# A change to a kernel

A Trainium2 kernel in raw Bass. Each change is traced through the code before it is run; then its result is given, and at the end why.

## The inputs

From the reference program:

~~~python
kernel_name = 'mk_seq_preln_d2_jaxref_r8_30d22e'
~~~

The reference program's inputs, by name, type and shape:

~~~text
L0_attn_x: float32 [8, 512, 128]
L0_attn_W_pe: float32 [8, 62]
L0_attn_b_pe: float32 [62]
L0_attn_stt_energy: float32 [1, 16, 1, 31]
L0_attn_W_fc: float32 [128, 128]
L0_attn_gamma: float32 [128]
L0_attn_beta: float32 [128]
L0_ffn_w_gate: float32 [352, 128]
L0_ffn_w_up: float32 [352, 128]
L0_ffn_w_down: float32 [128, 352]
L1_attn_qkv_w: float32 [128, 384]
L1_attn_qkv_b: float32 [384]
L1_attn_qn_scale: float32 [8]
L1_attn_qn_bias: float32 [8]
L1_attn_kn_scale: float32 [8]
L1_attn_kn_bias: float32 [8]
L1_attn_ttt_gate: float32 [128, 512]
L1_attn_ttt_val: float32 [128, 512]
L1_attn_ttt_proj: float32 [512, 128]
L1_attn_proj_w: float32 [128, 128]
L1_attn_proj_b: float32 [128]
L1_ffn_Wg: float32 [128, 8]
L1_ffn_bg: float32 [8]
L1_ffn_W1: float32 [8, 128, 512]
L1_ffn_b1: float32 [8, 512]
L1_ffn_W2: float32 [8, 512, 128]
L1_ffn_b2: float32 [8, 128]
~~~

## The kernel

This version passes the check below. Parts that the changes do not touch are left out, as marked.

~~~python
from contextlib import ExitStack
import numpy as np
import concourse.bass as bass
from concourse import mybir
F32 = mybir.dt.float32
I32 = mybir.dt.int32
U32 = mybir.dt.uint32
ALU = mybir.AluOpType
ACT = mybir.ActivationFunctionType
AX = mybir.AxisListType
P = 128
STOP = 99
class Signal:
    def __init__(self, sem, unit, credit):
        self.sem, self.unit, self.credit = sem, unit, credit
    def at(self, count):
        return count * self.unit + self.credit * self.unit
    def again(self, total):
        return Signal(self.sem, self.unit, self.credit + total)
def build(nc, L0_attn_x, L0_attn_W_pe, L0_attn_b_pe, L0_attn_stt_energy, L0_attn_W_fc, L0_attn_gamma,
# ... lines 21 to 24 left out
    NB, L, D = L0_attn_x.shape
    T = NB * L
    NT = T // P
    TPB = L // P
    K = L0_attn_stt_energy.shape[-1]
    H = L0_attn_stt_energy.shape[1]
    HD = D // H
    HG = 4
    GP = HG * K
    NG = H // HG
    PAD = K - 1
    LN_EPS, GN_EPS = 1e-5, 1e-6
    with ExitStack() as ctx:
        def sb(name, *shape, dt=F32):
            return ctx.enter_context(nc.sbuf_tensor(name, list(shape), dt))
        def signal(name, unit=1, credit=0):
            s = Signal(ctx.enter_context(nc.semaphore(name)), unit, credit)
            if credit:
                credited.append(s)
            return s
        credited = []
        bank = [ctx.enter_context(nc.psum_tensor(f"bank{i}", [P, 512], F32)) for i in range(8)]
        X = sb("X", P, NT, D)
        XN = sb("XN", P, NT, D)
        ident = sb("ident", P, P)
# ... lines 50 to 52 left out
        w_dyn = sb("w_dyn", P, NG, P)
        w_gate = sb("w_gate", P, NG, P)
        w_pe = sb("w_pe", P, 2 * K)
# ... lines 56 to 58 left out
        stt = sb("stt", P, NG)
        w_fc = sb("w_fc", P, D)
        w_fcT = sb("w_fcT", P, D)
        gamma = sb("gamma", P, D)
        beta = sb("beta", P, D)
        stats = sb("stats", P, NT, 6)
        mean = sb("mean", P, NT)
        ve = sb("ve", P, NT)
        std = sb("std", P, NT)
        rs0 = sb("rs0", P, NT)
        rs1 = sb("rs1", P, NT)
# ... lines 70 to 75 stand in the diff
            v = arena[:, at:at + n]
            if dt is not None:
                v = v.bitcast(dt)
            if len(shape) == 1:
                return v
            names = "abcdef"[:len(shape)]
            return v.rearrange(f"p ({' '.join(names)}) -> p {' '.join(names)}",
                               **{n: s for n, s in zip(names[1:], shape[1:])})
        ci_dram = nc.dram_tensor("ci_scratch", (NB, D, L), F32, kind="Internal").ap()
        en_dram = nc.dram_tensor("energy_scratch", (NB, H * K, L), F32, kind="Internal").ap()
# ... lines 86 to 88 left out
        consts_in = signal("consts_in", 16)
# ... lines 90 to 94 left out
        ln = {k: signal(f"ln_{k}") for k in ("stats", "step", "ve", "std", "out")}
        fp4_step = signal("fp4_step")
        N_FIRST = H + 2 * HG + NG + 1
        block = ctx.enter_context(nc.Block())
        n_consts = [0]
# ... lines 100 to 110 left out
        prod_ready = signal("prod_ready", credit=2)
        energy_ready = signal("energy_ready", credit=2)
        energy_saved = [signal(f"energy_saved{s}", 16, credit=1) for s in range(2)]
        TC = P
# ... lines 115 to 118 left out
        NV, NPB = 4, 4
# ... lines 120 to 147 left out
        vk = list(range(NPOOL, K))
# ... lines 149 to 161 left out
            made_at.append((now, x))
        units = [x for _, x in sorted(made_at, key=lambda m: m[0]) if x is not vu[-1]] + [vu[-1]]
        cvT = view(0, 2, L)
# ... lines 165 to 171 stand in the diff
        FI = L0_ffn_w_gate.shape[0]
        FC = -(-FI // P)
        FP = FC * P
        QN = TPB * FI
        HB = view(0, NT, FI)
        o4 = NT * FI
        hq = view(o4, 2, TPB, FP)
        o4 += 2 * TPB * FP
        hqT = view(o4, 2, FP)
        o4 += 2 * FP
        xq = view(o4, 2, L)
        xqT = view(o4 + 2 * L, 2, L)
        o4 += 4 * L
# ... lines 185 to 192 stand in the diff
        wguT = sb("wguT", P, 2, FP)
        wdT = sb("wdT", P, FC, D)
        wn_zero = signal("wn_zero")
        wn_in = signal("wn_in", 16)
        wq_ready = signal("wq_ready")
        wqT_mm = signal("wqT_mm")
        wqT_ready = signal("wqT_ready")
# ... lines 200 to 249 left out
        q_scaled = signal("q_scaled")
        q_ready = signal("q_ready")
# ... lines 252 to 324 left out
        before = sb("before", P, P)
# ... lines 326 to 330 left out
        XR = [view(17000 + k * NT * RW, NT, RW) for k in range(TOPK)]
        xrT = view(17000 + TOPK * NT * RW, 2, L)
        o9 = 17000 + TOPK * NT * RW + 2 * L
        RS, RS_ONE_HOT = 14, 10
# ... lines 335 to 345 left out
        minus_half = sb("minus_half", P, TPB)
        gate_k = sb("gate_k", P, TOPK, NT)
        put_at = sb("put_at", P, NA, dt=U32)
# ... lines 349 to 358 stand in the diff
        filled = signal("filled", 16)
        scattered = signal("scattered", 16)
        o10 = 0
# ... lines 362 to 379 left out
        Y = view(17000, TOPK, NT, D)
        NQ = 4
        ex = {"b1s": rt["xT"].again(NB), "b1_mm": wfcT_mm.again(1), "b1": silu_ready.again(NT), "tr": hqT_mm.again(NT), "bT": hqT_ready.again(NT),
# ... lines 383 to 400 left out
        def layernorm_stats(dve, r, src, groups=NB, first=0):
            with dve.Fori(0, groups) as b:
                for j in range(TPB):
                    n = (b + first) * TPB + j
                    nc.vector.bn_stats(stats[:, bass.ds(n, 1), :], src[:, bass.ds(n, 1), :]).then_inc(ln["stats"].sem, ln["stats"].unit)
        def layernorm_rstd(dve, r, eps):
            dve.wait_ge(ln["stats"].sem, ln["stats"].at((r + 1) * NT))
# ... lines 408 to 410 left out
            v.tensor_tensor(rs0[:], mean_e, mean_o, ALU.add).then_inc(ln["step"].sem, ln["step"].unit)
            dve.wait_ge(ln["step"].sem, ln["step"].at(r * each + 1))
            v.tensor_tensor(rs1[:], mean_e, mean_o, ALU.subtract).then_inc(ln["step"].sem, ln["step"].unit)
            dve.wait_ge(ln["step"].sem, ln["step"].at(r * each + 2))
            v.tensor_tensor(rs2[:], m2_e, m2_o, ALU.add).then_inc(ln["step"].sem, ln["step"].unit)
            dve.wait_ge(ln["step"].sem, ln["step"].at(r * each + 3))
            v.scalar_tensor_tensor(rs3[:], rs1[:], 0.25, rs1[:], ALU.mult, ALU.mult).then_inc(ln["step"].sem, ln["step"].unit)
            dve.wait_ge(ln["step"].sem, ln["step"].at(r * each + 4))
            v.tensor_scalar(mean[:], rs0[:], 0.5, None, ALU.mult).then_inc(ln["step"].sem, ln["step"].unit)
            dve.wait_ge(ln["step"].sem, ln["step"].at(r * each + 5))
            v.scalar_tensor_tensor(rs1[:], rs2[:], 1.0 / D, rs3[:], ALU.mult, ALU.add).then_inc(ln["step"].sem, ln["step"].unit)
            dve.wait_ge(ln["step"].sem, ln["step"].at(r * each + 6))
            v.tensor_scalar(ve[:], rs1[:], eps, None, ALU.add).then_inc(ln["ve"].sem, ln["ve"].unit)
            dve.wait_ge(ln["std"].sem, ln["std"].at(r + 1))
            v.reciprocal(rs0[:], std[:]).then_inc(ln["step"].sem, ln["step"].unit)
            dve.wait_ge(ln["step"].sem, ln["step"].at(r * each + 7))
            v.tensor_tensor(rs1[:], rs0[:], rs0[:], ALU.mult).then_inc(ln["step"].sem, ln["step"].unit)
            dve.wait_ge(ln["step"].sem, ln["step"].at(r * each + 8))
            v.tensor_tensor(rs2[:], rs1[:], ve[:], ALU.mult).then_inc(ln["step"].sem, ln["step"].unit)
            dve.wait_ge(ln["step"].sem, ln["step"].at(r * each + 9))
            v.tensor_scalar(rs1[:], rs2[:], -0.5, 1.5, ALU.mult, ALU.add).then_inc(ln["step"].sem, ln["step"].unit)
# ... lines 432 to 437 stand in the diff
                nc.vector.tensor_scalar(
                    dst_of(j), src[:, bass.ds(n, 1), :], mean[:, bass.ds(n, 1)], rstd[:, bass.ds(n, 1)],
                    ALU.subtract, ALU.mult).then_inc(ln["out"].sem, ln["out"].unit)
        def layernorm_apply(dve, src, dst):
            with dve.Fori(0, NB) as b:
                layernorm_tiles(src, lambda j: dst[:, bass.ds(b * TPB + j, 1), :], b)
# ... lines 444 to 480 stand in the diff
            c, nb = shape
            small = [q_small[:, i, 0:c * nb].rearrange("p (c n) -> p c n", c=c) for i in (2 + s, 4 + s)]
            large = [q_tmp[:, i, 0:16 * c * nb].rearrange("p (c n k) -> p c n k", c=c, k=16) for i in (1 + s, 3 + s)]
            return small + large
        def round_scales(dve, k, s, src, shape):
            c, nb = shape
            over = list(src.shape)
            v, base = nc.vector, 9 + 4 * k
            am, iv = (q_small[:, i, 0:c * nb] for i in range(2))
            lo, sc, _, _ = round_parts(s, shape)
            v.tensor_reduce(am.rearrange("p (c n) -> p c n", c=c), src, AX.X, ALU.max, apply_absolute_value=True).then_inc(fp4_step.sem, fp4_step.unit)
            dve.wait_ge(fp4_step.sem, fp4_step.at(base + 1))
            v.tensor_scalar(q_small[:, 4 + s, 0:c * nb], am, 1.0 / 6.0, 1e-12, ALU.mult, ALU.max).then_inc(fp4_step.sem, fp4_step.unit)
            dve.wait_ge(fp4_step.sem, fp4_step.at(base + 2))
            v.reciprocal(iv, q_small[:, 4 + s, 0:c * nb]).then_inc(fp4_step.sem, fp4_step.unit)
            dve.wait_ge(fp4_step.sem, fp4_step.at(base + 3))
            v.tensor_scalar(q_small[:, 2 + s, 0:c * nb], iv, 1.0 - 2.0 ** -23, None, ALU.mult).then_inc(fp4_step.sem, fp4_step.unit)
        def round_divide(pool, k, s, src, shape):
            c, nb = shape
            pool.wait_ge(fp4_step.sem, fp4_step.at(9 + 4 * (k + 1)))
            pool.sem_inc(waited.sem, 1)
            lo, _, xn, _ = round_parts(s, shape)
            pool.tensor_tensor(out=xn, in0=src, in1=lo.unsqueeze(3).to_broadcast([P, c, nb, 16]), op=ALU.mult).then_inc(scaled_down.sem, scaled_down.unit)
        def round_levels(dve, k, s, shape):
            n = 16 * shape[0] * shape[1]
            v, base = nc.vector, 4 * k
            mg, xn, lv = q_tmp[:, 0, 0:n], q_tmp[:, 1 + s, 0:n], q_tmp[:, 3 + s, 0:n]
            dve.wait_ge(scaled_down.sem, scaled_down.at(k + 1))
            v.tensor_scalar(lv.bitcast(I32), xn.bitcast(I32), 0x7F800000, None, ALU.bitwise_and).then_inc(level_step.sem, level_step.unit)
# ... lines 510 to 515 left out
        X_SHAPE, H_SHAPE = (TPB, D // 16), (TPB, FI // 16)
# ... lines 517 to 529 left out
        def _(sp):
            x_v = L0_attn_x.rearrange("b (c p) d -> p (b c) d", p=P)
            for i in range(2):
                tiles = slice(i * NT // 2, (i + 1) * NT // 2)
# ... lines 534 to 633 left out
            sp.wait_ge(rt["put"].sem, rt["put"].at(NB + 1))
# ... lines 635 to 659 left out
            for q in range(NQ):
                sl = slice(q * NT // NQ, (q + 1) * NT // NQ)
# ... lines 662 to 664 left out
            for q in range(NQ):
                sp.wait_ge(out_lot.sem, out_lot.at(q + 1))
                sl = slice(q * NT // NQ, (q + 1) * NT // NQ)
# ... lines 668 to 670 left out
        def _(pool):
# ... lines 672 to 712 left out
            with pool.Fori(0, NB // 2) as i:
                for s in range(2):
                    b = 2 * i + s
                    pool.wait_ge(ln["out"].sem, ln["out"].at((b + 1) * TPB))
                    pool.wait_ge(ci_ready.sem, ci_ready.at(b + 1 - 2))
                    pool.tensor_copy(xs[:, s:s + 1, :], XNB[:, bass.ds(b, 1), :]).then_inc(xs_in.sem, xs_in.unit)
            pool.wait_ge(energy_ready.sem, energy_ready.at(NB * NG))
            for s in range(2):
                pool.wait_ge(energy_saved[s].sem, energy_saved[s].at(NB * NG // 2))
                pool.wait_ge(ci_saved[s].sem, ci_saved[s].at(NB // 2))
            pool.memset(cpad[:, :, 0:PAD], 0.0).then_inc(pad_zero.sem, pad_zero.unit)
            def soft(n):
                pool.wait_ge(e_max.sem, e_max.at(n + 1))
                pool.tensor_tensor(out=ew[:, n % 2], in0=ew[:, n % 2],
                                            in1=emax[:, n % 2:n % 2 + 1, :].to_broadcast([P, K, TC]), op=ALU.subtract).then_inc(e_sub.sem, e_sub.unit)
# ... lines 728 to 730 left out
            for n in range(NC2):
                pool.wait_ge(e_exp.sem, e_exp.at(n + 1))
                for x in units:
# ... lines 734 to 737 left out
                        soft(n + 1)
                    if pn >= NPB:
                        pool.wait_ge(summed_p.sem, summed_p.at(pn - NPB + 1))
# ... lines 741 to 746 stand in the diff
            pool.memset(hq[:, :, :, FI:], 0.0).then_inc(hq_zero.sem, hq_zero.unit)
            def x_quantized(g, s):
                pool.wait_ge(level_step.sem, level_step.at(4 * (g + 1)))
# ... lines 750 to 752 left out
                _, sc, _, lv = round_parts(s, X_SHAPE)
                pool.tensor_tensor(out=in_blocks(xq[:, s, :].rearrange("p (c d) -> p c d", c=TPB), TPB), in0=lv,
                                   in1=sc.unsqueeze(3).to_broadcast([P] + list(X_SHAPE) + [16]), op=ALU.mult).then_inc(xq_ready.sem, xq_ready.unit)
            def h_quantized(g, s):
# ... lines 757 to 760 left out
                _, sc, _, lv = round_parts(s, H_SHAPE)
                pool.tensor_tensor(out=in_blocks(hq[:, s, :, 0:FI], TPB), in0=lv,
                                   in1=sc.unsqueeze(3).to_broadcast([P] + list(H_SHAPE) + [16]), op=ALU.mult).then_inc(hq_ready.sem, hq_ready.unit)
            round_divide(pool, 0, 0, x_blocks(0), X_SHAPE)
            with pool.Fori(0, NB // 2 - 1) as i:
# ... lines 766 to 772 left out
            with pool.Fori(0, NB // 2 - 1) as i:
                for s in range(2):
                    round_divide(pool, NB + 2 * i + s + 1, 1 - s, h_blocks(2 * i + s + 1), H_SHAPE)
                    h_quantized(2 * i + s, s)
# ... lines 777 to 783 stand in the diff
                qv = QK[:, bass.ds(g * TPB, TPB), 0:D].rearrange("p c (h d) -> p c h d", d=HD)
                sh = [P, TPB, H, HD]
                pool.tensor_tensor(out=qv, in0=qv, in1=q_scale[:].unsqueeze(1).unsqueeze(1).to_broadcast(sh), op=ALU.mult).then_inc(q_scaled.sem, q_scaled.unit)
                pool.wait_ge(q_scaled.sem, q_scaled.at(g + 1))
                pool.wait_ge(kqT_mm.sem, kqT_mm.at(g + 1 - 2))
                pool.sem_inc(waited.sem, 1)
                pool.tensor_tensor(out=qS[:, s, :].rearrange("p (c h d) -> p c h d", c=TPB, d=HD), in0=qv,
                                              in1=q_bias[:].unsqueeze(1).unsqueeze(1).to_broadcast(sh), op=ALU.add).then_inc(q_ready.sem, q_ready.unit)
            by_pairs(pool, NB, q_affine)
            pool.wait_ge(yo_put[1].sem, yo_put[1].at(YO_FIRST))
            with pool.Fori(0, NB) as g:
                pool.tensor_tensor(out=X[:, bass.ds(g * TPB, TPB), :], in0=X[:, bass.ds(g * TPB, TPB), :],
                                               in1=b_proj[:].unsqueeze(1).to_broadcast([P, TPB, D]), op=ALU.add).then_inc(xb_ready.sem, xb_ready.unit)
            pool.tensor_scalar(aI[:], ident[:], NS_A, None, ALU.mult).then_inc(ns["ident"].sem, ns["ident"].unit)
            pool.wait_ge(ns["upd"].sem, ns["upd"].at(3 * STEPS))
            for k in range(TOPK):
                pool.iota(XR[k][:, :, D:].bitcast(I32), [[P, NT]], base=k * T, channel_multiplier=1).then_inc(ns["ident"].sem, ns["ident"].unit)
            pool.wait_ge(ns["ident"].sem, ns["ident"].at(1 + TOPK))
            def scatter(k, n):
                pool.indirect_dma_start(
                    out=buf_dram, out_offset=bass.IndirectOffsetOnAxis(ap=put_at[:, k * NT + n:k * NT + n + 1], axis=0),
                    in_=XR[k][:, n, :], in_offset=None, bounds_check=ROWS - 1, oob_is_err=False).then_inc(scattered.sem, scattered.unit)
            pool.wait_ge(filled.sem, filled.at(N_FILLED))
            for g in range(NB + 1):
# ... lines 808 to 810 left out
                if g:
                    pool.wait_ge(rt["put"].sem, rt["put"].at(g))
                    for j in range(TPB):
                        scatter(0, (g - 1) * TPB + j)
            pool.wait_ge(rt["put"].sem, rt["put"].at(NB + 1))
            pool.wait_ge(rt["copied"].sem, rt["copied"].at(NB))
            for n in range(NT):
                scatter(1, n)
            with pool.Fori(0, NE // 2) as i:
                for s in range(2):
                    for q in range(3):
                        pool.wait_ge(ex["y"].sem, ex["y"].at(6 * i + 3 * s + q + 1))
                        pool.sem_inc(waited.sem, 1)
                        b = (q + s) % 2
                        for j in range(4 * q, min(4 * q + 4, CT)):
                            r = P if j < CT - 1 else CL
                            pool.indirect_dma_start(
                                out=y_dram, out_offset=bass.IndirectOffsetOnAxis(ap=y_at[0:r, s, j:j + 1], axis=0),
                                in_=yo[0:r, b, j % 4, :], in_offset=None, bounds_check=TOPK * T - 1, oob_is_err=False).then_inc(yo_put[b].sem, yo_put[b].unit)
        @block.scalar
        def _(act):
            layernorm_root(act, 0)
            act.wait_ge(first_in.sem, first_in.at(N_FIRST))
            with act.Fori(0, NB // 2) as i:
                for s in range(2):
                    for g in range(NG):
                        n = NG * (2 * i + s) + g
                        act.wait_ge(gates.sem, gates.at(n + 1))
                        act.wait_ge(prod_ready.sem, prod_ready.at(n + 1 - 2))
                        nc.scalar.activation(sg[0:GP, g % 2, :], bank[4 + g % 2][0:GP, :], ACT.Sigmoid,
                                                          bias=b_gate[0:GP, :]).then_inc(sig_ready.sem, sig_ready.unit)
                        act.wait_ge(prod_ready.sem, prod_ready.at(n + 1))
                        act.wait_ge(energy_saved[g % 2].sem, energy_saved[g % 2].at((NG // 2) * (2 * i + s) + g // 2))
                        nc.scalar.activation(en[0:GP, g % 2, :], pr[0:GP, g % 2, :], ACT.Identity,
                                                             bias=stt[0:GP, g:g + 1]).then_inc(energy_ready.sem, energy_ready.unit)
            for n in range(NC2):
                act.wait_ge(e_sub.sem, e_sub.at(n + 1))
# ... lines 848 to 853 stand in the diff
                nc.scalar.activation(xqT[:, s, :], bank[s][:], ACT.Identity).then_inc(xqT_ready.sem, xqT_ready.unit)
                for j in range(TPB):
                    n = g * TPB + j
# ... lines 857 to 860 left out
            def down(g, s):
                for j in range(TPB):
# ... lines 863 to 865 left out
                    nc.scalar.activation(hqT[:, j % 2, :], bank[j % 2][:, 0:FP], ACT.Copy).then_inc(hqT_ready.sem, hqT_ready.unit)
            by_pairs(act, NB, down)
            layernorm_root(act, 3)
            def qkv(g, s):
# ... lines 870 to 873 left out
                nc.scalar.activation(SQ[:, bass.ds(g * TPB, TPB), :], QK[:, bass.ds(g * TPB, TPB), :], ACT.Square).then_inc(qk_squared.sem, qk_squared.unit)
# ... lines 875 to 928 left out
                    act.wait_ge(rt["mm"].sem, rt["mm"].at(g - 1))
                nc.scalar.activation(xrT[:, g % 2, :], bank[6][:], ACT.Identity).then_inc(rt["xT"].sem, rt["xT"].unit)
                nc.scalar.activation(XR[1][:, g * TPB:(g + 1) * TPB, 0:D], XR[0][:, g * TPB:(g + 1) * TPB, 0:D], ACT.Identity).then_inc(rt["copied"].sem, rt["copied"].unit)
# ... lines 932 to 942 left out
            act.wait_ge(rt["shifted"].sem, rt["shifted"].at(1))
            nc.scalar.activation(PR, LG, ACT.Exp).then_inc(rt["exp"].sem, rt["exp"].unit)
            act.wait_ge(ex["b1"].sem, ex["b1"].at(1))
            def expert(e, s):
# ... lines 947 to 949 left out
                for c in range(FCH):
                    for q, (at, w) in enumerate(QS):
                        z = (e * FCH + c) * 3 + q
                        act.wait_ge(ex["h_mm"].sem, ex["h_mm"].at(z + 1))
                        nc.scalar.activation(hE[:, c, at:at + w], bank[2 + q][:, 0:w], ACT.Gelu_apprx_tanh,
                                                           bias=b1_s[:, s, c:c + 1]).then_inc(ex["gelu"].sem, ex["gelu"].unit)
            by_pairs(act, NE, expert)
        @block.tensor
        def _(pe):
# ... lines 959 to 961 left out
            nc.tensor.transpose(bank[7][:, 0:P], w_fc[:], ident[:]).then_inc(wfcT_mm.sem, wfcT_mm.unit)
# ... lines 963 to 969 left out
            def energy_parts(b, s):
                pe.wait_ge(ci_ready.sem, ci_ready.at(b + 1))
                for g in range(NG):
                    n = NG * b + g
                    pe.wait_ge(prod_ready.sem, prod_ready.at(n + 1 - 2))
# ... lines 975 to 977 left out
            with pe.Fori(0, NB // 2 - 1) as i:
                for s in range(2):
                    running_sum(2 * i + s + 1, 1 - s)
                    energy_parts(2 * i + s, s)
# ... lines 982 to 991 stand in the diff
                    if x[0] == "p":
                        pn += 1
                        pe.wait_ge(pprod.sem, pprod.at(pn))
                        src = prodp[(pn - 1) % NPB]
                    else:
                        vn += 1
                        pe.wait_ge(vprod.sem, vprod.at(vn))
                        src = prodv[(vn - 1) % NV]
                    flat = src.rearrange("p d t -> p (d t)")
                    for hf in range(2):
                        m = nc.tensor.matmul(bank[2 * (n % 2) + hf][:], ident[:], flat[:, hf * 512:(hf + 1) * 512],
# ... lines 1003 to 1013 left out
            with pe.Fori(0, NB // 2) as i:
                for s in range(2):
                    b = 2 * i + s
                    pe.wait_ge(cvT_in[s].sem, cvT_in[s].at(i + 1))
                    pe.wait_ge(res_ready.sem, res_ready.at(b + 1 - 2))
                    for j in range(TPB):
# ... lines 1020 to 1030 stand in the diff
                pe.wait_ge(xq_ready.sem, xq_ready.at(g + 1))
                pe.wait_ge(xqT_ready.sem, xqT_ready.at(g + 1 - 2))
                for j in range(TPB):
                    m = nc.tensor.transpose(bank[s][:, j * P:(j + 1) * P], xq[:, s, j * P:(j + 1) * P], ident[:])
                m.then_inc(xqT_mm.sem, xqT_mm.unit)
            def gate_up(g, s, last=False):
                pe.wait_ge(xqT_ready.sem, xqT_ready.at(g + 1))
                for j in range(TPB):
# ... lines 1039 to 1043 left out
                    nc.tensor.matmul(bank[2 + j % 2][:, 0:FI], lhs, wguT[:, 0, 0:FI], start=True, stop=True)
                    nc.tensor.matmul(bank[4 + j % 2][:, 0:FI], lhs, wguT[:, 1, 0:FI], start=True, stop=True).then_inc(gu_mm.sem, gu_mm.unit)
# ... lines 1046 to 1050 left out
            def h_transposes(g, s, j):
# ... lines 1052 to 1054 left out
                for c in range(FC):
                    m = nc.tensor.transpose(bank[j % 2][:, c * P:(c + 1) * P], hq[:, s, j, c * P:(c + 1) * P], ident[:])
                m.then_inc(hqT_mm.sem, hqT_mm.unit)
            def down(g, s):
                h_transposes(g, s, 0)
                pe.wait_ge(x2_ready.sem, x2_ready.at(g + 1 - 2))
                for j in range(TPB):
# ... lines 1062 to 1065 left out
                    for c in range(FC):
                        m = nc.tensor.matmul(bank[6 + s][:, j * P:(j + 1) * P], hqT[:, j % 2, c * P:(c + 1) * P], wdT[:, c, :],
                                             start=c == 0, stop=c == FC - 1)
                    m.then_inc(down_tile.sem, down_tile.unit)
            by_pairs(pe, NB, down)
            for c in range(HC):
                m = nc.tensor.transpose(bank[5][:, c * P:(c + 1) * P], Wp_[:, c, :], ident[:])
            m.then_inc(wpT_mm.sem, wpT_mm.unit)
# ... lines 1074 to 1080 stand in the diff
                pe.wait_ge(xT5_ready.sem, xT5_ready.at(g + 1))
                for j in range(TPB):
                    pe.wait_ge(v_biased.sem, v_biased.at((g - 1) * TPB + j + 1))
                    nc.tensor.matmul(bank[2 + j][:, 0:3 * D], xT5[:, s, j * P:(j + 1) * P], w_qkv[:], start=True, stop=True).then_inc(qkv_mm.sem, qkv_mm.unit)
            by_pairs(pe, NB, qkv)
            pe.wait_ge(v_biased.sem, v_biased.at(NT))
            def transposes(g, s):
                pe.wait_ge(k_ready.sem, k_ready.at(g + 1))
                pe.wait_ge(kT_ready.sem, kT_ready.at(g + 1 - 2))
                for j in range(TPB):
                    nc.tensor.transpose(bank[s][:, j * P:(j + 1) * P], kS[:, s, j * P:(j + 1) * P], ident[:])
                pe.wait_ge(q_ready.sem, q_ready.at(g + 1))
                pe.wait_ge(qT_ready.sem, qT_ready.at(g + 1 - 2))
                for j in range(TPB):
                    m = nc.tensor.transpose(bank[2 + s][:, j * P:(j + 1) * P], qS[:, s, j * P:(j + 1) * P], ident[:])
# ... lines 1096 to 1099 left out
            def mm(out_, lhsT, rhs, start=True, stop=True):
                return nc.tensor.matmul(out_, lhsT, rhs, start=start, stop=stop)
            for r in range(STEPS):
                def slot(c):
                    return (c // TPB) % 2, c % TPB
                def hidden_a(n, c):
                    N, (s, j) = r * NT + n, slot(c)
                    pe.wait_ge(tt["s"].sem, tt["s"].at(N))
                    mm(bank[0][:], kT_l[:, s, j * P:(j + 1) * P], Wg_[:]).then_inc(tt["a"].sem, tt["a"].unit)
# ... lines 1109 to 1230 left out
                pe.wait_ge(rt["xn"].sem, rt["xn"].at(g + 1))
# ... lines 1232 to 1241 left out
                    pe.wait_ge(rt["put"].sem, rt["put"].at(g))
# ... lines 1243 to 1246 left out
                t.then_inc(rt["mm"].sem, rt["mm"].unit)
# ... lines 1248 to 1281 left out
            pe.wait_ge(rt["put"].sem, rt["put"].at(NB + 1))
# ... lines 1283 to 1318 left out
        def _(dve):
# ... lines 1320 to 1333 left out
            def energies(b, s, i):
                for g in range(NG):
# ... lines 1336 to 1338 left out
                    nc.vector.scalar_tensor_tensor(
                        out=pr[0:GP, g % 2, :], in0=bank[2 + g % 2][0:GP, :], scalar=b_dyn[0:GP, :],
                        in1=sg[0:GP, g % 2, :], op0=ALU.add, op1=ALU.mult).then_inc(prod_ready.sem, prod_ready.unit)
# ... lines 1342 to 1353 left out
            def soft_max(n):
                dve.wait_ge(e_in[n % 2].sem, e_in[n % 2].at(n // 2 + 1))
                nc.vector.tensor_reduce(emax[:, n % 2, :], ew[:, n % 2].rearrange("p k t -> p t k"), AX.X, ALU.max).then_inc(e_max.sem, e_max.unit)
            def soft_sum(n):
                dve.wait_ge(e_exp.sem, e_exp.at(n + 1))
                nc.vector.tensor_reduce(esum[:, n % 2, :], ew[:, n % 2].rearrange("p k t -> p t k"), AX.X, ALU.add).then_inc(e_sum.sem, e_sum.unit)
# ... lines 1360 to 1362 left out
            def conv_scale(n):
# ... lines 1364 to 1367 left out
                for hf in range(2):
                    ins = nc.vector.tensor_tensor(
                        cvo[:, n % 2, hf * (HD // 2):(hf + 1) * (HD // 2), :],
# ... lines 1371 to 1377 stand in the diff
            for n in range(NC2):
                def product(dst, k):
                    return nc.vector.tensor_tensor(dst, cpad[:, :, n * TC + k:n * TC + k + TC],
                                                   ew[:, n % 2, k:k + 1, :].to_broadcast([P, HD, TC]), ALU.mult)
# ... lines 1382 to 1401 left out
                        nc.vector.tensor_tensor(dst, dst, prodx, ALU.add).then_inc(vprod.sem, vprod.unit)
                        dve.wait_ge(vprod.sem, vprod.at(vn + 1))
                    vn += 1
# ... lines 1405 to 1443 stand in the diff
                    n = g * TPB + j
                    dve.wait_ge(silu_ready.sem, silu_ready.at(n + 1))
                    nc.vector.tensor_tensor(HB[:, bass.ds(n, 1), :], silu[:, j % 2:j % 2 + 1, :],
                                                       bank[4 + j % 2][:, 0:FI].unsqueeze(1), ALU.mult).then_inc(h_ready.sem, h_ready.unit)
# ... lines 1448 to 1450 left out
            with dve.Fori(0, NB // 2 - 1) as i:
# ... lines 1452 to 1464 left out
            def add_down(g, s):
                dve.wait_ge(down_tile.sem, down_tile.at((g + 1) * TPB))
                nc.vector.tensor_tensor(XB[:, bass.ds(g, 1), :], bank[6 + s][:].unsqueeze(1), XB[:, bass.ds(g, 1), :], ALU.add).then_inc(x2_ready.sem, x2_ready.unit)
# ... lines 1468 to 1500 left out
            with dve.Fori(0, NB) as g:
                dve.wait_ge(qk_squared.sem, qk_squared.at(g + 1))
                sl = bass.ds(g * TPB, TPB)
# ... lines 1504 to 1520 left out
            def unit(g, s):
                sl = bass.ds(g * TPB, TPB)
# ... lines 1523 to 1525 left out
                sh = [P, TPB, H, HD]
# ... lines 1527 to 1600 left out
                        dve.wait_ge(ns["ident"].sem, ns["ident"].at(1))
# ... lines 1602 to 1623 left out
            def moments(g):
                tiles, base = slice(g * TPB, (g + 1) * TPB), RS * g
# ... lines 1626 to 1628 left out
                for j in range(TPB):
                    ins = v.bn_stats(g_stats[:, j, :], X[:, g * TPB + j, :])
# ... lines 1631 to 1642 left out
            def normalise_tokens(g):
# ... lines 1644 to 1653 left out
                for j in range(TPB):
                    n = g * TPB + j
                    ins = v.tensor_scalar(XR[0][:, n, 0:D], X[:, n, :], gs[:, 8, j:j + 1], gs[:, 7, j:j + 1], ALU.subtract, ALU.mult)
                ins.then_inc(rt["xn"].sem, rt["xn"].unit)
            def wide(x, n):
                return x.unsqueeze(2).to_broadcast([P, n, NE])
            def first_choices(g):
                tiles, base = slice(g * TPB, (g + 1) * TPB), RS * g
                dve.wait_ge(rt["mm"].sem, rt["mm"].at(g + 1))
                TT(LG[:, tiles, :], bank[7][:, 0:TPB * NE].rearrange("p (c e) -> p c e", e=NE),
                   b_rt[:].unsqueeze(1).to_broadcast([P, TPB, NE]), ALU.add).then_inc(rt["logits"].sem, rt["logits"].unit)
                dve.wait_ge(rt["logits"].sem, rt["logits"].at(g + 1))
# ... lines 1666 to 1677 left out
            def first_places(g):
                tiles, base = slice(g * TPB, (g + 1) * TPB), RS * g
# ... lines 1680 to 1692 left out
                v.tensor_copy(put_at[:, tiles], gs[:, 11, :]).then_inc(rt["put"].sem, rt["put"].unit)
                dve.wait_ge(rt["put"].sem, rt["put"].at(g + 1))
# ... lines 1695 to 1734 left out
            for e in range(NE):
                ins = v.tensor_tensor_scan(T2[:, :, e], ones[:, 0:NT], T1[:, :, e], 0.0, ALU.mult, ALU.add)
# ... lines 1737 to 1752 left out
            v.tensor_copy(put_at[:, NT:], ROW[:, 3]).then_inc(rt["put"].sem, rt["put"].unit)
            TT(LG, LG, wide(ROW[:, 0], NT), ALU.subtract).then_inc(rt["shifted"].sem, rt["shifted"].unit)
# ... lines 1755 to 1808 left out
            for q in range(NQ):
# ... lines 1810 to 1814 left out
                for n in lot:
                    dve.wait_ge(out_add.sem, out_add.at(n + 1))
                    ins = v.scalar_tensor_tensor(out=X[:, n, :], in0=Y[:, 1, n, :], scalar=gate_k[:, 1, n:n + 1],
# ... lines 1818 to 1836 left out
    for i, (shape, dtype) in enumerate(_OUTS):
# ... lines 1838 to 1843 left out
~~~

## The check

Each version is built for the chip and then run in the instruction-level simulator with its race detector on. The run must end, and the outputs must be finite and agree with the reference within bounds. A version can fail by a data race, a semaphore race, a deadlock, NaN or inf, wrong values, a read of memory that it has not written, or a refusal by the build. The simulator fills memory that was never written with NaN and refuses most reads of bytes that still belong to an earlier tile.

## Change 1, to the kernel above

~~~diff
--- before.py
+++ after.py
@@ -70,6 +70,7 @@
         rs2 = sb("rs2", P, NT)
         rs3 = sb("rs3", P, NT)
         rstd = sb("rstd", P, NT)
+        shift = sb("shift", P, NT)
         arena = sb("arena", P, 30000)
         def view(at, *shape, dt=None):
             n = int(np.prod(shape))
@@ -165,7 +166,9 @@
         cvT_in = [signal(f"cvT_in{s}", 16) for s in range(2)]
         fc = signal("fc", credit=2)
         res_ready = signal("res_ready", credit=2)
-        scaled = signal("scaled")
+        logits_shifted = signal("logits_shifted")
+        shift_ready = signal("shift_ready")
+        xbeta_ready = signal("xbeta_ready")
         shifted = signal("shifted")
         x1_ready = signal("x1_ready")
         stored = signal("stored", 16)
@@ -185,8 +188,6 @@
         silu = view(o4, 2, FI)
         o4 += 2 * FI
         WNc = sb("WNc", P, 3 * FC, P)
-        WQ = view(o4, 3 * FC, P)
-        o4 += 3 * FC * P
         q_tmp = view(o4, 5, QN)
         assert o4 + 5 * QN <= 30000
         q_small = sb("q_small", P, 6, QN // 16)
@@ -349,10 +350,10 @@
         buf_dram = nc.dram_tensor("expert_in_scratch", (ROWS, RW), F32, kind="Internal").ap()
         y_dram = nc.dram_tensor("expert_out_scratch", (TOPK * T, D), F32, kind="Internal").ap()
         rt = {"x": energy_ready.again(NB * NG), "xT_mm": xT5_mm.again(NB), "xT": xT5_ready.again(NB),
-              "mm": fc.again(NB), "logits": res_ready.again(NB), "shifted": scaled.again(NB),
+              "mm": fc.again(NB), "logits": res_ready.again(NB), "shifted": logits_shifted,
               "exp": e_exp.again(NC2), "step": fp4_step.again(9 + 4 * 2 * NB), "prefix_mm": wqT_mm.again(1),
               "index": wq_ready.again(1), "ve": ln["ve"].again(4), "inv": ln["std"].again(4),
-              "xn": ln["out"].again(4 * NT), "put": q_scaled.again(NB), "copied": q_ready.again(NB)}
+              "xn": ln["out"].again(3 * NT), "put": q_scaled.again(NB), "copied": q_ready.again(NB)}
         N_FILLED = ROWS // (P * FR) + 1 + TOPK * T * D // (P * 2048)
         fill_made = signal("fill_made")
         rt_made = signal("rt_made")
@@ -432,6 +433,8 @@
             dve.wait_ge(ln["step"].sem, ln["step"].at(r * each + 10))
             v.tensor_tensor(rstd[:], rs1[:], rs0[:], ALU.mult).then_inc(ln["step"].sem, ln["step"].unit)
             dve.wait_ge(ln["step"].sem, ln["step"].at(r * each + 11))
+        def layernorm_shift(dve, k):
+            nc.vector.scalar_tensor_tensor(shift[:], mean[:], -1.0, rstd[:], ALU.mult, ALU.mult).then_inc(shift_ready.sem, shift_ready.unit)
         def layernorm_tiles(src, dst_of, b):
             for j in range(TPB):
                 n = b * TPB + j
@@ -444,37 +447,34 @@
         def layernorm_root(act, r):
             act.wait_ge(ln["ve"].sem, ln["ve"].at(r + 1))
             nc.scalar.activation(std[:], ve[:], ACT.Sqrt).then_inc(ln["std"].sem, ln["std"].unit)
-        def fp4_levels(dve, r, src):
-            nb = int(np.prod(src.shape[1:-1]))
+        w_tmp = view(2 * K * TC + HD * (PAD + L), 4, 3 * FC * P)
+        WQ = w_tmp[:, 0, :].rearrange("p (a b) -> p a b", b=P)
+        def fp4_levels(dve, src):
+            nb = src.shape[1]
             am, sc, fl, iv, lo = (q_small[:, i, 0:nb] for i in range(5))
-            sh = [P] + list(src.shape[1:-1])
-            def like(v):
-                return v if len(sh) == 2 else v.rearrange("p (a b) -> p a b", a=sh[1])
-            xn, ex, mg, bg = (q_tmp[:, i, 0:16 * nb] for i in range(4))
-            def wide(v):
-                v = v.rearrange("p (n k) -> p n k", k=16)
-                return v if len(sh) == 2 else v.rearrange("p (a b) k -> p a b k", a=sh[1])
-            over = list(src.shape)
+            xn, ex, mg, bg = (w_tmp[:, i, :] for i in range(4))
+            def by_value(x):
+                return x.unsqueeze(2).to_broadcast([P, nb, 16])
             v = nc.vector
-            v.tensor_reduce(like(am), src, AX.X, ALU.max, apply_absolute_value=True).then_inc(fp4_step.sem, fp4_step.unit)
-            dve.wait_ge(fp4_step.sem, fp4_step.at(r * 9 + 1))
+            v.tensor_reduce(am, src, AX.X, ALU.max, apply_absolute_value=True).then_inc(fp4_step.sem, fp4_step.unit)
+            dve.wait_ge(fp4_step.sem, fp4_step.at(1))
             v.tensor_scalar(sc, am, 1.0 / 6.0, 1e-12, ALU.mult, ALU.max).then_inc(fp4_step.sem, fp4_step.unit)
-            dve.wait_ge(fp4_step.sem, fp4_step.at(r * 9 + 2))
+            dve.wait_ge(fp4_step.sem, fp4_step.at(2))
             v.reciprocal(iv, sc).then_inc(fp4_step.sem, fp4_step.unit)
-            dve.wait_ge(fp4_step.sem, fp4_step.at(r * 9 + 3))
+            dve.wait_ge(fp4_step.sem, fp4_step.at(3))
             v.tensor_scalar(lo, iv, 1.0 - 2.0 ** -23, None, ALU.mult).then_inc(fp4_step.sem, fp4_step.unit)
-            dve.wait_ge(fp4_step.sem, fp4_step.at(r * 9 + 4))
-            v.tensor_tensor(wide(xn), src, like(lo).unsqueeze(len(sh)).to_broadcast(over), ALU.mult).then_inc(fp4_step.sem, fp4_step.unit)
-            dve.wait_ge(fp4_step.sem, fp4_step.at(r * 9 + 5))
+            dve.wait_ge(fp4_step.sem, fp4_step.at(4))
+            v.tensor_tensor(xn.rearrange("p (n k) -> p n k", k=16), src, by_value(lo), ALU.mult).then_inc(fp4_step.sem, fp4_step.unit)
+            dve.wait_ge(fp4_step.sem, fp4_step.at(5))
             v.tensor_scalar(ex.bitcast(I32), xn.bitcast(I32), 0x7F800000, None, ALU.bitwise_and).then_inc(fp4_step.sem, fp4_step.unit)
-            dve.wait_ge(fp4_step.sem, fp4_step.at(r * 9 + 6))
+            dve.wait_ge(fp4_step.sem, fp4_step.at(6))
             v.tensor_scalar(mg, ex, 1.0, 1.5 * 2.0 ** 22, ALU.max, ALU.mult).then_inc(fp4_step.sem, fp4_step.unit)
-            dve.wait_ge(fp4_step.sem, fp4_step.at(r * 9 + 7))
+            dve.wait_ge(fp4_step.sem, fp4_step.at(7))
             v.tensor_tensor(bg, xn, mg, ALU.add).then_inc(fp4_step.sem, fp4_step.unit)
-            dve.wait_ge(fp4_step.sem, fp4_step.at(r * 9 + 8))
+            dve.wait_ge(fp4_step.sem, fp4_step.at(8))
             v.tensor_tensor(ex, bg, mg, ALU.subtract).then_inc(fp4_step.sem, fp4_step.unit)
-            dve.wait_ge(fp4_step.sem, fp4_step.at(r * 9 + 9))
-            return wide(ex), like(sc).unsqueeze(len(sh)).to_broadcast(over)
+            dve.wait_ge(fp4_step.sem, fp4_step.at(9))
+            return ex.rearrange("p (n k) -> p n k", k=16), by_value(sc)
         def in_blocks(v, c):
             return v.rearrange("p c (n k) -> p c n k", k=16)
         def round_parts(s, shape):
@@ -741,6 +741,10 @@
                     pool.tensor_tensor(out=prodp[pn % NPB], in0=cpad[:, :, n * TC + k:n * TC + k + TC],
                                                 in1=ew[:, n % 2, k:k + 1, :].to_broadcast([P, HD, TC]), op=ALU.mult).then_inc(pprod.sem, pprod.unit)
                     pn += 1
+            pool.wait_ge(consts_in.sem, consts_in.at(n_consts[0]))
+            for b in range(NB):
+                pool.tensor_tensor(out=X[:, b * TPB:(b + 1) * TPB, :], in0=X[:, b * TPB:(b + 1) * TPB, :],
+                                   in1=beta[:].unsqueeze(1).to_broadcast([P, TPB, D]), op=ALU.add).then_inc(xbeta_ready.sem, xbeta_ready.unit)
             pool.wait_ge(conv_out.sem, conv_out.at(NC2))
             pool.wait_ge(conv_saved[0].sem, conv_saved[0].at(NC2 // 2))
             pool.wait_ge(conv_saved[1].sem, conv_saved[1].at(NC2 // 2))
@@ -777,7 +781,6 @@
             round_divide(pool, 2 * NB - 1, 1, h_blocks(NB - 1), H_SHAPE)
             h_quantized(NB - 2, 0)
             h_quantized(NB - 1, 1)
-            pool.wait_ge(consts_in.sem, consts_in.at(n_consts[0]))
             def q_affine(g, s):
                 pool.wait_ge(unit_ready.sem, unit_ready.at(g + 1))
                 pool.sem_inc(waited.sem, 1)
@@ -848,6 +851,9 @@
                 nc.scalar.activation(ew[:, n % 2], ew[:, n % 2], ACT.Exp).then_inc(e_exp.sem, e_exp.unit)
             layernorm_root(act, 1)
             layernorm_root(act, 2)
+            act.wait_ge(shift_ready.sem, shift_ready.at(1))
+            for n in range(NT):
+                nc.scalar.activation(XN[:, n, :], X[:, n, :], ACT.Identity, bias=shift[:, n:n + 1], scale=rstd[:, n:n + 1]).then_inc(ln["out"].sem, ln["out"].unit)
             def gate_up(g, s):
                 act.wait_ge(xqT_mm.sem, xqT_mm.at(g + 1))
                 act.wait_ge(gu_mm.sem, gu_mm.at((g - 1) * TPB))
@@ -982,10 +988,15 @@
             running_sum(NB - 1, 1)
             energy_parts(NB - 2, 0)
             energy_parts(NB - 1, 1)
+            pe.wait_ge(prod_ready.sem, prod_ready.at(NB * NG))
+            pe.wait_ge(wq_ready.sem, wq_ready.at(1))
+            for i in range(3):
+                for c in range(FC):
+                    m = nc.tensor.transpose(bank[5 + i][:, c * P:(c + 1) * P], WQ[:, i * FC + c, :], ident[:])
+            m.then_inc(wqT_mm.sem, wqT_mm.unit)
+            pe.wait_ge(wqT_ready.sem, wqT_ready.at(1))
             vn = pn = 0
             for n in range(NC2):
-                if n == 0:
-                    pe.wait_ge(prod_ready.sem, prod_ready.at(NB * NG))
                 if n >= 2:
                     pe.wait_ge(conv_out.sem, conv_out.at(n - 1))
                 for u, x in enumerate(units):
@@ -1020,11 +1031,6 @@
                         m = nc.tensor.matmul(bank[s][:, j * P:(j + 1) * P], cvT[:, s, j * P:(j + 1) * P], w_fcT[:],
                                              start=True, stop=True)
                     m.then_inc(fc.sem, fc.unit)
-            pe.wait_ge(wq_ready.sem, wq_ready.at(1))
-            for i in range(3):
-                for c in range(FC):
-                    m = nc.tensor.transpose(bank[5 + i][:, c * P:(c + 1) * P], WQ[:, i * FC + c, :], ident[:])
-            m.then_inc(wqT_mm.sem, wqT_mm.unit)
             pe.wait_ge(res_ready.sem, res_ready.at(NB))
             pe.wait_ge(wqT_ready.sem, wqT_ready.at(1))
             def x_transposes(g, s):
@@ -1074,7 +1080,7 @@
             pe.wait_ge(x2_ready.sem, x2_ready.at(NB))
             pe.wait_ge(wpT_ready.sem, wpT_ready.at(1))
             def qkv(g, s):
-                pe.wait_ge(ln["out"].sem, ln["out"].at(3 * NT + (g + 1) * TPB))
+                pe.wait_ge(ln["out"].sem, ln["out"].at(2 * NT + (g + 1) * TPB))
                 for j in range(TPB):
                     m = nc.tensor.transpose(bank[s][:, j * P:(j + 1) * P], xs5[:, s, j * P:(j + 1) * P], ident[:])
                 m.then_inc(xT5_mm.sem, xT5_mm.unit)
@@ -1371,7 +1377,16 @@
                         bank[2 * (n % 2) + hf][:].rearrange("p (d t) -> p d t", t=TC),
                         einv[:, n % 2:n % 2 + 1, :].to_broadcast([P, HD // 2, TC]), ALU.mult)
                 ins.then_inc(conv_out.sem, conv_out.unit)
+            dve.wait_ge(consts_in.sem, consts_in.at(n_consts[0]))
+            blocks = WNc[:].rearrange("p a b -> p (a b)").rearrange("p (n k) -> p n k", k=16)
+            level, scale = fp4_levels(dve, blocks)
+            nc.vector.tensor_tensor(w_tmp[:, 0, :].rearrange("p (n k) -> p n k", k=16), level, scale, ALU.mult).then_inc(wq_ready.sem, wq_ready.unit)
             soft_max(0)
+            dve.wait_ge(wqT_mm.sem, wqT_mm.at(1))
+            nc.vector.tensor_copy(wguT[:, 0, :], bank[5][:, 0:FP])
+            nc.vector.tensor_copy(wguT[:, 1, :], bank[6][:, 0:FP])
+            nc.vector.tensor_copy(wdT[:].rearrange("p a b -> p (a b)"), bank[7][:, 0:FP]).then_inc(wqT_ready.sem, wqT_ready.unit)
+            dve.wait_ge(wqT_ready.sem, wqT_ready.at(1))
             dve.wait_ge(cpad_in.sem, cpad_in.at(1))
             vn = tn = 0
             soft_sum(0)
@@ -1405,39 +1420,37 @@
                 if n + 1 < NC2:
                     soft_sum(n + 1)
             conv_scale(NC2 - 1)
-            dve.wait_ge(consts_in.sem, consts_in.at(n_consts[0]))
             with dve.Fori(0, NB // 2) as i:
                 for s in range(2):
                     b = 2 * i + s
                     dve.wait_ge(fc.sem, fc.at(b + 1))
                     nc.vector.tensor_tensor(XNB[:, bass.ds(b, 1), :], bank[s][:].unsqueeze(1), XNB[:, bass.ds(b, 1), :], ALU.add).then_inc(res_ready.sem, res_ready.unit)
-            dve.wait_ge(res_ready.sem, res_ready.at(NB))
-            layernorm_stats(dve, 1, XN)
+                    dve.wait_ge(res_ready.sem, res_ready.at(b + 1))
+                    for j in range(TPB):
+                        n = b * TPB + j
+                        nc.vector.bn_stats(stats[:, bass.ds(n, 1), :], XN[:, bass.ds(n, 1), :]).then_inc(ln["stats"].sem, ln["stats"].unit)
             layernorm_rstd(dve, 1, GN_EPS)
-            layernorm_apply(dve, XN, XN)
-            dve.wait_ge(ln["out"].sem, ln["out"].at(2 * NT))
-            with dve.Fori(0, NB) as b:
-                sl = bass.ds(b * TPB, TPB)
-                nc.vector.tensor_tensor(XN[:, sl, :], XN[:, sl, :], gamma[:].unsqueeze(1).to_broadcast([P, TPB, D]), ALU.mult).then_inc(scaled.sem, scaled.unit)
-                dve.wait_ge(scaled.sem, scaled.at(b + 1))
-                nc.vector.tensor_tensor(XN[:, sl, :], XN[:, sl, :], beta[:].unsqueeze(1).to_broadcast([P, TPB, D]), ALU.add).then_inc(shifted.sem, shifted.unit)
+            for b in range(NB):
+                tiles = range(b * TPB, (b + 1) * TPB)
+                for n in tiles:
+                    ins = nc.vector.scalar_tensor_tensor(out=XN[:, n, :], in0=XN[:, n, :], scalar=mean[:, n:n + 1], in1=gamma[:],
+                                                         op0=ALU.subtract, op1=ALU.mult)
+                ins.then_inc(shifted.sem, shifted.unit)
+                dve.wait_ge(xbeta_ready.sem, xbeta_ready.at(b + 1))
                 dve.wait_ge(shifted.sem, shifted.at(b + 1))
-                nc.vector.tensor_tensor(X[:, sl, :], X[:, sl, :], XN[:, sl, :], ALU.add).then_inc(x1_ready.sem, x1_ready.unit)
-            dve.wait_ge(x1_ready.sem, x1_ready.at(NB))
-            layernorm_stats(dve, 2, X)
+                for n in tiles:
+                    ins = nc.vector.scalar_tensor_tensor(out=X[:, n, :], in0=XN[:, n, :], scalar=rstd[:, n:n + 1], in1=X[:, n, :],
+                                                         op0=ALU.mult, op1=ALU.add)
+                ins.then_inc(x1_ready.sem, x1_ready.unit)
+                dve.wait_ge(x1_ready.sem, x1_ready.at(b + 1))
+                for n in tiles:
+                    nc.vector.bn_stats(stats[:, n, :], X[:, n, :]).then_inc(ln["stats"].sem, ln["stats"].unit)
             layernorm_rstd(dve, 2, LN_EPS)
-            layernorm_apply(dve, X, XN)
-            def blocks(v):
-                return v.rearrange("p (n k) -> p n k", k=16)
-            level, scale = fp4_levels(dve, 0, blocks(WNc[:].rearrange("p a b -> p (a b)")))
-            nc.vector.tensor_tensor(blocks(WQ.rearrange("p a b -> p (a b)")), level, scale, ALU.mult).then_inc(wq_ready.sem, wq_ready.unit)
-            dve.wait_ge(wqT_mm.sem, wqT_mm.at(1))
-            nc.vector.tensor_copy(wguT[:, 0, :], bank[5][:, 0:FP])
-            nc.vector.tensor_copy(wguT[:, 1, :], bank[6][:, 0:FP])
-            nc.vector.tensor_copy(wdT[:].rearrange("p a b -> p (a b)"), bank[7][:, 0:FP]).then_inc(wqT_ready.sem, wqT_ready.unit)
-            dve.wait_ge(ln["out"].sem, ln["out"].at(3 * NT))
+            layernorm_shift(dve, 0)
+            dve.wait_ge(wqT_ready.sem, wqT_ready.at(1))
             def x_scales(g, s):
                 dve.wait_ge(xq_ready.sem, xq_ready.at(g - 1))
+                dve.wait_ge(ln["out"].sem, ln["out"].at(NT + (g + 1) * TPB))
                 round_scales(dve, g, s, x_blocks(g), X_SHAPE)
             def make_h(g, s):
                 for j in range(TPB):
~~~

### Trace

1. Hunks in order.
- New tile `shift` [P, NT].
- `scaled` goes; `logits_shifted`, `shift_ready` and `xbeta_ready` arrive.
- `WQ` leaves the o4 chain, so `q_tmp` moves down by 3·FC·P words.
- `rt["shifted"]` uses a fresh signal; `rt["xn"]` is based on 3·NT.
- `layernorm_shift` is added.
- `fp4_levels` works in `w_tmp`, an arena view at `2*K*TC + HD*(PAD+L)`, with `WQ` as its slot 0.
- Pool adds `beta` into X after its products; its later consts wait goes.
- ACT writes XN for round 2 from X, `shift`, `rstd`.
- PE transposes WQ into banks 5-7 before the convolution; the later copy goes.
- The qkv wait becomes 2·NT based.
- DVE quantizes the weights before `soft_max(0)` and copies banks 5-7 after it.
- DVE groupnorm and residual are fused, with stats inline; `x_scales` waits on `ln["out"]`.

2. Sizes. `bank[s][:]` added to one XNB row gives TPB·D = 512. Two halves of 512 columns cover HD·TC, so HD = 8 with TC = 128. `flat` holds HD·TC = 1024 words, one product buffer.

3. Do the `ln["out"]` counts hold? Round 0 gives NT (DVE), round 1 now gives none, round 2 gives NT (ACT), and round 3 gives NT. `x_scales` waits NT+(g+1)·TPB: g=0 needs NT+TPB, and the last g needs 2·NT. qkv waits 2·NT+(g+1)·TPB. Routing starts from 3·NT. All three match. The increments come from two engines, but ACT's begin only after `shift_ready`, long after DVE finished round 0. DVE's round 3 begins after `x_scales` waited for 2·NT. No wait can be met by the wrong increments.

4. `ln["stats"]`: round 1 adds TPB in each of NB trips, total 2·NT; round 2 brings 3·NT. `layernorm_rstd` waits (r+1)·NT. In the Fori, each trip waits `res_ready.at(b + 1)` before `bn_stats` reads XN, with the credit of 2 included by `at`. The dropped wait for NB is covered trip by trip.

5. Other counts: `fp4_step` gets 9 increments (one reduce, eight more), so `base` 9+4k and `again(9 + ...)` hold. `wqT_mm`, `wq_ready` and `wqT_ready` each still get 1. `rt["shifted"]` starts at 0 on the new semaphore and is waited at 1. This settles the reuse tables.

6. Groupnorm arithmetic. Old: ((XN−mean)·rstd)·gamma + beta + X. New: (XN−mean)·gamma, then ·rstd + (X+beta). Equal up to rounding. For b=0: TPB operations write XN, the last increments `shifted`; waits `xbeta_ready` 1 and `shifted` 1; then X is written, `x1_ready` 1 is waited, then stats. Queue order on VectorE is strict FIFO, and the last instruction's completion carries the earlier ones. The middle b and b=NB−1 repeat this. `mean` and `rstd` are overwritten by round 2 only after all `x1_ready` waits.

7. Does Pool's `X += beta` race with a reader? Layernorm 0 read X on DVE; Pool had waited for `ln["out"]` through `(b + 1) * TPB`, so for b=NB−1 all NT outputs are done. DVE touches X again only after `xbeta_ready.at(b + 1)`. `beta` and `gamma` are loaded under `consts_in`, waited on both Pool and DVE. GpSimd accesses only SBUF here.

8. ACT round 2: `Identity` with bias `shift` and scale `rstd` gives X·rstd − mean·rstd. Both are [P,1] operands, which the Trainium skill allows for ScalarE (scale and bias as per-partition pointers). `shift` is written after step 11 was waited, and `mean` at step 5. ACT waits `shift_ready` 1. X is complete because DVE waited `x1_ready` earlier. XN's previous readers finished under the same wait. DVE overwrites X in `add_down` only after `x_scales` saw 2·NT, so ACT's reads are over.

9. Banks. PE writes banks 5-7 after `prod_ready.at(NB * NG)`, so ACT's sigmoid read of bank 5 and DVE's reads of banks 2-3 are finished. The running-sum banks are left out, but `energy_parts(NB - 1, 1)` waited for the last `ci_ready`. DVE copies after `wqT_mm`, and PE waits `wqT_ready` before the convolution. The convolution uses banks `2 * (n % 2) + hf`, 0 to 3. Each transpose is inside one 2 KiB bank.

10. Cycle test. DVE: quantize → `wq_ready` → `soft_max(0)` → wait `wqT_mm`. PE: energies → wait `wq_ready` → transposes → wait `wqT_ready`. `soft_max(0)` needs only `e_in`, not the convolution on PE. Pool may fill NPB products and stop for PE, which DVE releases. No cycle among these. The consts wait moves ahead of the convolution on DVE; SP's issue order is left out, so whether a const load waits on the convolution cannot be read. The loading of WNc is left out as well.

11. `w_tmp` against the convolution. `ew` and `cpad` have sizes 2·K·TC and HD·(PAD+L), so the view starts at their sum, which would sit just past them. DVE's last use of its temporaries is the product that raises `wq_ready`, issued before `soft_max(0)`. WQ remains in use until PE's transposes. DVE product buffers come after the `wqT_ready` wait. Can Pool's `prodp` hit WQ? Pool starts after `e_exp` 1, with no printed wait on `wqT_mm`, so this would race if `prodp` lay at the first 3·FC·P words. FC·P fits one bank, so WQ has at most 1536 words, two product buffers. The placement of `prodp` and `prodv` is left out, so this stays unsettled; the printed lines show no overlap.

12. `w_tmp` against the energy phase. DVE now writes there without waiting `energy_saved` or `ci_saved`, on which Pool waits before clearing `cpad`. Lines 1342-1353 before it are left out, and so are the places of `pr`, `en`, `xs`. Overlap needs those buffers to reach past `ew` plus `cpad`. No printed line shows that.

13. Capacity and reuse. `q_small` slices need nb = 3·FC·P/16 columns, as before. `w_tmp` has four slots of at most 1536 words. `q_tmp` moving down still follows `silu`, its users start after the convolution, and its assert gets looser. `shift` adds 128 or so bytes. Semaphores grow by two.

14. Weighing: all printed counts, banks and orders close. The riskiest new access is DVE's and PE's use of `w_tmp`; for DVE products it is closed by `dve.wait_ge(wqT_mm.sem, wqT_mm.at(1))`, while the Pool and energy-phase neighbours rest on an unseen layout. The expectation is a pass, with a data race as the main alternative.

Verdict before the run: it passes the check (chance of passing: 69 in 100).

### Result

The version passed the check.

## Why change 1 passed

A near version deadlocked:

~~~text
DeadlockException: Deadlock detected!
simulate(): machine quiescent with 21 timeline(s) still parked — deadlock:
  core 0 I-1221: parked on SemWait { wait: SyncWait { sync_type: semaphore, id: 165, ant_name: Some("h_ready"), wait_mode: sem_ge_reg, wait_value: None, wait_reg: Some("Pool_tmp_1218") }, receive_overhead_ns: 8 }
  core 0 I-2301: parked on SemWait { wait: SyncWait { sync_type: semaphore, id: 148, ant_name: Some("scaled"), wait_mode: sem_ge_imm, wait_value: Some(9), wait_reg: None }, receive_overhead_ns: 8 }
[cut]
~~~

From that version to this one:

~~~diff
--- before.py
+++ after.py
@@ -167,5 +167,5 @@
         fc = signal("fc", credit=2)
         res_ready = signal("res_ready", credit=2)
-        scaled = signal("scaled")
+        logits_shifted = signal("logits_shifted")
         shift_ready = signal("shift_ready")
         xbeta_ready = signal("xbeta_ready")
@@ -351,5 +351,5 @@
         y_dram = nc.dram_tensor("expert_out_scratch", (TOPK * T, D), F32, kind="Internal").ap()
         rt = {"x": energy_ready.again(NB * NG), "xT_mm": xT5_mm.again(NB), "xT": xT5_ready.again(NB),
-              "mm": fc.again(NB), "logits": res_ready.again(NB), "shifted": scaled.again(NB),
+              "mm": fc.again(NB), "logits": res_ready.again(NB), "shifted": logits_shifted,
               "exp": e_exp.again(NC2), "step": fp4_step.again(9 + 4 * 2 * NB), "prefix_mm": wqT_mm.again(1),
               "index": wq_ready.again(1), "ve": ln["ve"].again(4), "inv": ln["std"].again(4),
@@ -742,4 +742,5 @@
                                                 in1=ew[:, n % 2, k:k + 1, :].to_broadcast([P, HD, TC]), op=ALU.mult).then_inc(pprod.sem, pprod.unit)
                     pn += 1
+            pool.wait_ge(consts_in.sem, consts_in.at(n_consts[0]))
             for b in range(NB):
                 pool.tensor_tensor(out=X[:, b * TPB:(b + 1) * TPB, :], in0=X[:, b * TPB:(b + 1) * TPB, :],
@@ -781,5 +782,4 @@
             h_quantized(NB - 2, 0)
             h_quantized(NB - 1, 1)
-            pool.wait_ge(consts_in.sem, consts_in.at(n_consts[0]))
             def q_affine(g, s):
                 pool.wait_ge(unit_ready.sem, unit_ready.at(g + 1))
~~~

`rt["shifted"]` is the easiest place to break. The old groupnorm raised `scaled` once per trip of its NB loop, and the routing stage reused it as `scaled.again(NB)`. The change removes that loop, so the credit of NB no longer has producers. What keeps the count right is `"shifted": logits_shifted`: a fresh signal with credit 0, raised once by the `TT(LG, LG, ...)` line and waited with `act.wait_ge(rt["shifted"].sem, rt["shifted"].at(1))`, so 1 meets 1.

The near version kept `scaled = signal("scaled")` and `scaled.again(NB)` . Its message shows I-2301 parked on `scaled` with wait value 9, that is NB + 1 with NB = 8, while the only increment left is the one of the logits subtraction. At most 1 arrives, so the wait never ends. The rule comes from the code, in `again` and `at`; the message confirms the value. The parked wait on `h_ready` is not explained by these lines, and the message is cut.

The near version also lacked Pool's `consts_in` wait before the `beta` addition. The passing version has it in front of the loop. Whether its absence would race is not run apart from this deadlock.

The trace in hindsight. The forecast was right. Step 5 decided it: "`rt["shifted"]` starts at 0 on the new semaphore and is waited at 1", the count that the near version got wrong, with 9 waited. Step 7 names the `consts_in` wait on Pool, the other changed place. Recounted: `ln["out"]` reaches NT, 2·NT and 3·NT with round 1 giving none; `fp4_step` has 9; semaphores grow by 3 − 1 = 2; `shift` takes 32 words, 128 bytes. Steps 10, 11 and 12 rested on left-out lines: SP's issue order, the places of `prodp` and `prodv`, and the energy buffers. The simulator's pass settles these doubts for its run, not for the chip.

To carry over. When a change removes the increments of a signal that a later phase reuses through `again(total)`, recount the producers against every remaining total, or check that the reuse moved to a fresh signal.
